# A change to a kernel

A Trainium2 kernel in raw Bass. Each change is traced through the code before it is run; then its result is given, and at the end why.

## The inputs

From the reference program:

~~~python
kernel_name = 'mk_seq_preln_d2_jaxref_r4_ba83b3'
~~~

The reference program's inputs, by name, type and shape:

~~~text
L0_attn_x: float32 [8, 512, 256]
L0_attn_Wq: float32 [256, 256]
L0_attn_Aq: float32 [256, 8]
L0_attn_Bq: float32 [8, 256]
L0_attn_Wk: float32 [256, 256]
L0_attn_Ak: float32 [256, 8]
L0_attn_Bk: float32 [8, 256]
L0_attn_Wv: float32 [256, 256]
L0_attn_Av: float32 [256, 8]
L0_attn_Bv: float32 [8, 256]
L0_attn_Wp: float32 [256, 256]
L0_ffn_gate_w: float32 [8, 256]
L0_ffn_gate_bank: float32 [8, 256, 512]
L0_ffn_up_bank: float32 [8, 256, 512]
L0_ffn_down_bank: float32 [8, 512, 256]
L1_attn_W_in: float32 [3072, 256]
L1_attn_b_in: float32 [3072]
L1_attn_W_out: float32 [256, 1024]
L1_attn_b_out: float32 [256]
L1_ffn_w_gate: float32 [704, 256]
L1_ffn_w_up: float32 [704, 256]
L1_ffn_w_down: float32 [256, 704]
~~~

## The kernel

This version passes the check below. Parts that the changes do not touch are left out, as marked.

~~~python
from contextlib import ExitStack
import math
import numpy as np
import concourse.bass as bass
from concourse import mybir
from concourse.alu_op_type import AluOpType as ALU
ACT = mybir.ActivationFunctionType
AX = mybir.AxisListType
F32, F16, BF16 = mybir.dt.float32, mybir.dt.float16, mybir.dt.bfloat16
I32, U32 = mybir.dt.int32, mybir.dt.uint32
P = 128
B, T, D = 8, 512, 256
N_TOK = B * T
N_TILES = N_TOK // P
QT = T // P
C = D // P
# ... lines 17 to 26 left out
W1_SCALE = 64.0
# ... lines 28 to 30 left out
SLOTS = N_TOK // P + E - 1
RAW_RING = 2
L1_PARTS = (SLOTS - 7) // 2
GU_LEN, DN_LEN = 2 * D // P * H0, H0 // P * D
H1 = 704
FP4_BLOCK = 16
# ... lines 37 to 44 left out
    def add(self, k=1):
# ... lines 46 to 54 left out
def wait(eng, sem, value):
    if isinstance(value, int) and value <= 0:
        return
    eng.wait_ge(sem, value)
def layernorm_stats(block, stats, s_bn, n_bn, s_st, s_sd):
    mv, sd = stats["mv"], stats["sd"]
    @block.vector
    def _(dve):
        for t in range(N_TILES):
            if n_bn:
                wait(dve, s_bn, n_bn - N_TILES + t + 1)
            dve.bn_aggr(mv[:, t, :], stats["bn"][:, t, :]).then_inc(s_st, 1)
        dve.wait_ge(s_st, N_TILES)
        dve.tensor_scalar(sd[:, :], mv[:, :, 1], EPS, None, ALU.add).then_inc(s_st, 1)
        dve.wait_ge(s_sd, 1)
        dve.reciprocal(stats["rstd"][:, :], sd[:, :]).then_inc(s_sd, 1)
    @block.scalar
    def _(act):
        act.wait_ge(s_st, N_TILES + 1)
        act.activation(sd[:, :], sd[:, :], ACT.Sqrt).then_inc(s_sd, 1)
def attention(block, layer, x_sb, stats, consts, w, sem, sb, banks, aside=None):
    LAG_T, LAG_HI, LAG_LO, LAG_PV, LAG_WA, LAG_WV = LAGS[layer]
    LAG_OUT = LAG_PV + 3
    L1 = layer == 1
    if L1:
# ... lines 80 to 82 left out
        AT_PROJ, YT_LAG = (55, 56, 57, 58), 1
    else:
        AT_1, AT_XT, AT_0 = (4, 8, 11, 14), (20, 22, 25, 26), (29, 32, 35, 38)
        AT_PROJ, YT_LAG = (57, 58, 60, 61), 3
# ... lines 87 to 94 left out
    PIECES = 12 if L1 else 4
    S, PT, W, ob = banks[0:2], banks[2:5], banks[5:7], banks[7]
    LOW = F16 if L1 else BF16
    ident_f, ident_b, ident_h, mask = consts["ident_f"], consts["ident_b"], consts["ident_h"], consts["mask"]
# ... lines 99 to 103 left out
    xn = sb(f"xn{layer}", [P, 2, D], F32)
# ... lines 105 to 124 left out
    s_max = sem("max_ready")
# ... lines 126 to 135 left out
    s_xn = sem("xn_ready")
# ... lines 137 to 140 left out
    s_y = sem("y_ready")
# ... lines 142 to 157 left out
        for _ in nxt:
# ... lines 159 to 164 left out
    TAIL = AT_PROJ[-1] + 1 + LAG_WV
# ... lines 166 to 180 left out
    def run(eng, prologue, slot, tallies, next_batch=lambda: None, besides=None):
        def batch(b, first, last):
            next_batch()
            for k in range(GROUPS):
                if first and besides:
                    besides(eng, k)
                slot(b, 0, k, last)
                if not first and k + GROUPS < TAIL:
                    slot(b, -1, k + GROUPS, False)
        prologue()
        batch(0, True, False)
        with eng.Fori(1, B - 1) as b:
            for t in tallies:
                t.enter(b - 1)
            batch(b, False, False)
        for t in tallies:
            t.leave(B - 2)
        batch(B - 1, False, True)
        for k in range(GROUPS, TAIL):
            slot(B - 1, 0, k, True)
    @block.tensor
    def _(pe):
# ... lines 203 to 230 left out
        def pv(b, h, g):
# ... lines 232 to 238 left out
            for i in GROUP_TILES[g]:
                o = ob[:, i * OW:(i + 1) * OW]
                for kt in range(i + 1):
                    hi, lo = p_hi[g][:, h % 2, off:off + P], p_lo[g][:, h % 2, off:off + P]
# ... lines 243 to 254 left out
        def fill(cur, off, kind, *a):
            b = cur + off
            bank, _ = work_banks.next(kind)
# ... lines 258 to 261 left out
            if kind == "stack":
# ... lines 263 to 265 left out
                rows = P if L1 else K0
# ... lines 267 to 285 left out
            elif kind == "piece":
                half, p = a
                if L1:
                    t, j = piece_parts(p)
                    cols = slice(t * 1024 + half * 512, t * 1024 + half * 512 + 512)
                    width = 512
                else:
                    j, width = p, 384
                    cols = slice(half * 384, half * 384 + 384)
                wait(pe, s_xnT, b * QT + j + 1)
                if L1:
                    terms = [(x, w_, c) for x, w_ in ((0, 0), (0, 1), (1, 0)) for c in range(C)]
# ... lines 298 to 346 left out
    def _(act):
# ... lines 348 to 358 left out
        def hi(b, h, g):
# ... lines 360 to 363 left out
        def take(kind, b, *a):
            bank, n = work_banks.next(kind)
            if kind == "stack":
# ... lines 367 to 369 left out
                rows = P if L1 else K0
                dst = stack[0:rows, h % 2, 0:2 * T] if r == 0 else stack[0:rows, h % 2, 2 * T:3 * T]
                src = W[bank][:, :].bitcast(LOW)[0:rows, 0:2 * T if r == 0 else T]
# ... lines 373 to 433 left out
        run(act, prologue, slot, [work_banks.t], besides=aside and aside[0])
    @block.vector
    def _(dve):
# ... lines 437 to 446 left out
        def lo(b, h, g):
# ... lines 448 to 477 left out
        def take(kind, b, *a):
            bank, n = work_banks.next(kind)
# ... lines 480 to 501 left out
            elif kind == "proj":
# ... lines 503 to 505 left out
                src = W[bank][:, 0:D]
# ... lines 507 to 518 left out
                              stats["mv"][:, bass.ds(tile, 1), 0], stats["rstd"][:, bass.ds(tile, 1)],
# ... lines 520 to 553 left out
        run(dve, prologue, slot, [work_banks.t], besides=aside and aside[1])
    @block.gpsimd
    def _(pool):
# ... lines 557 to 591 left out
        def rotate(b, half, p):
# ... lines 593 to 597 left out
            src = t_buf[:, p % 4, :].rearrange("p (h d) -> p h d", d=64)
# ... lines 599 to 652 left out
        run(pool, prologue, slot, [chain], besides=aside and aside[2])
class L1Weights:
    def __init__(self, nc, scope, sem, w_raw):
        self.sb = lambda name, shape, dt: scope.enter_context(nc.sbuf_tensor(name + "_sb", shape, dt, side="right"))
        self.w_raw = w_raw[:, :, :].rearrange("p r n -> p (r n)").rearrange("p (c n) -> p c n", c=C)
        self.w_out = self.sb("w_out1", [P, HEADS * DH1 // P, D], F32)
        self.bias = self.sb("bias1", [P, 3 * HEADS * DH1], F32)
# ... lines 660 to 666 left out
    def load_columns(self, sp, d, i, of):
        n = 3 * HEADS * DH1 // of
        cols = bass.ds(i * n, n)
# ... lines 670 to 681 left out
        for dst, src in rest:
            sp.dma_start(dst, src).then_inc(self.s_load, 16)
        self.loads += len(rest)
def l1_attention(nc, x_sb, stats, consts, pos, ys, l1, raw_scope, sem, psb, scope):
    banks = [scope.enter_context(nc.psum_tensor(f"a1_bank{i}", [P, 512], F32)) for i in range(8)]
    w_in = l1.sb("w_in1", [P, 2, C, 3 * HEADS * DH1], F16)
    w_raw, bias = l1.w_raw, l1.bias
    bn, mv, sd, rstd = (stats[k] for k in ("bn", "mv", "sd", "rstd"))
# ... lines 690 to 721 left out
        def _(dve):
            partial_stats(dve, 0)
            variances(dve, GROUP_A)
            for c in range(C):
                dve.wait_ge(s_hi, c + 1)
                dve.scalar_tensor_tensor(out=w_in[:, 1, c, :], in0=w_raw[:, c, :], scalar=W1_SCALE,
                                         in1=w_in[:, 0, c, :], op0=ALU.mult, op1=ALU.subtract)
            invert(dve, GROUP_A)
        @block.sync
        def _(sp):
            sp.wait_ge(l1.s_load, 16 * l1.loads)
        @block.gpsimd
        def _(pool):
            for t in range(QT):
                add_results(pool, t)
            pool.wait_ge(l1.s_bias, 16 * L1_PARTS)
            v = bias[:, 2 * HEADS * DH1:]
            pool.tensor_scalar(v, v, V_SCALE, 1.0, ALU.mult, ALU.mult).then_inc(s_scaled, 1)
        @block.scalar
        def _(act):
            act.wait_ge(l1.s_raw, 16 * L1_PARTS)
            for c in range(C):
                act.activation(w_in[:, 0, c, :], w_raw[:, c, :], ACT.Copy, scale=W1_SCALE).then_inc(s_hi, 1)
            roots(act, GROUP_A)
# ... lines 746 to 773 left out
def load_expert(sp, d, w_raw, s_raw, e):
    raw = w_raw[:, e % RAW_RING, 0:GU_LEN].rearrange("p (c m n) -> p c m n", c=C, m=2)
    for dst, src in ((raw[:, :, 0, :], d["L0_ffn_gate_bank"][e].rearrange("(c p) n -> p c n", p=P)),
                     (raw[:, :, 1, :], d["L0_ffn_up_bank"][e].rearrange("(c p) n -> p c n", p=P)),
                     (w_raw[:, e % RAW_RING, GU_LEN:].rearrange("p (c n) -> p c n", n=D),
                      d["L0_ffn_down_bank"][e].rearrange("(c p) n -> p c n", p=P))):
        sp.dma_start(dst, src).then_inc(s_raw[e % RAW_RING], 16)
def moe(nc, d, x_sb, stats, consts, pos, xs, raw, l1_scope, sem, tensors, s_ln):
    ys = nc.dram_tensor("sorted_results", (SLOTS * P, D), F32).ap()
    ident_f, ident_h = consts["ident_f"], consts["ident_h"]
    with ExitStack() as scope:
        sb = tensors(scope)
        w_gu = sb("w_gu", [P, 2, E, C, 2 * H0], F16)
        w_dn = sb("w_dn", [P, 2, E, H0 // P, D], F16)
# ... lines 788 to 795 left out
def moe_route(nc, d, x_sb, stats, ident_f, sem, sb, s_ln, xs, raw, w_gu, w_dn, pos, tile_expert, banks):
# ... lines 797 to 799 left out
    gate = sb("gate", [P, C, E], F32)
# ... lines 801 to 806 left out
    rows = sb("rows", [P, N_TILES, 2 * D], F16)
# ... lines 808 to 816 left out
    s_h = sem("h_ready")
# ... lines 818 to 839 left out
    after = range(ALONG, E * W_PIECES)
    with nc.Block() as block:
        layernorm_stats(block, stats, None, 0, *s_ln)
        @block.sync
        def _(sp):
            for dst, src in ((gate[:, :, :], d["gate_wT"].rearrange("(c p) e -> p c e", p=P)), (tri[:, :], d["tri"]),
                             (ones[:, :], d["ones"]), (rank[:, :], d["rank"]), (tile_no[:, :], d["tile_no"])):
                sp.dma_start(dst, src).then_inc(s_small, 16)
            for e in range(RAW_RING, E):
                sp.wait_ge(s_wlo, (e - RAW_RING + 1) * W_PIECES)
                load_expert(sp, d, w_raw, s_raw, e)
            sp.wait_ge(s_small, 80)
        @block.vector
        def _(dve):
# ... lines 854 to 864 left out
                    dve.tensor_scalar(h[:, t % H_RING, :], x_sb[:, t, :], stats["mv"][:, t, 0:1], stats["rstd"][:, t:t + 1],
                                      ALU.subtract, ALU.mult).then_inc(s_h, 1)
# ... lines 867 to 876 left out
            def step(ins):
                nonlocal n
                ins.then_inc(s_d, 1)
                n += 1
                dve.wait_ge(s_d, n)
# ... lines 882 to 907 left out
            src, dst, k = 2, 3, 1
            while k < E:
# ... lines 910 to 912 left out
                src, dst, k = dst, src, 2 * k
# ... lines 914 to 951 left out
        def _(act):
            def weights_high(k):
# ... lines 954 to 956 left out
                raw_, hi = cut(e, q, 0)
# ... lines 958 to 971 left out
        def _(pool):
            pool.wait_ge(s_pos, 1)
            for t in range(N_TILES):
                pool.wait_ge(s_rows, t + 1)
                pool.indirect_dma_start(xs[:, :], bass.IndirectOffsetOnAxis(ap=pos[:, t:t + 1], axis=0),
                                        rows[:, t, :], None).then_inc(s_scat, 16)
            pool.wait_ge(s_scat, 16 * N_TILES)
def moe_experts(nc, d, l1, ident_h, sem, sb, xs, ys, w_gu, w_dn, tile_expert, banks):
# ... lines 980 to 982 left out
    silu = sb("silu", [P, 2, H0], F32)
# ... lines 984 to 988 left out
    s_xt = sem("rows_transposed")
    s_xT = sem("xT_moe_ready")
    s_gu = sem("gate_up_ready")
    s_silu = sem("silu_ready")
    s_hid = sem("hidden_ready")
    s_hh = sem("hidden_high_ready")
    s_hl = sem("hidden_low_ready")
    s_ht = sem("hidden_transposed")
    s_hT = sem("hidT_ready")
    s_y = sem("down_ready")
# ... lines 999 to 1001 left out
    HEAD, TAIL = 6, SLOTS - 1
    assert TAIL - HEAD == 2 * L1_PARTS and HEAD == 6
    def run(eng, step):
        for s in range(-1, HEAD):
            step(s, s % 2, s // 2)
        with eng.Fori(0, (TAIL - HEAD) // 2) as i:
            step(i * 2 + HEAD, 0, i + HEAD // 2)
            step(i * 2 + HEAD + 1, 1, i + HEAD // 2)
        for s in range(TAIL, SLOTS + 3):
            step(s, s % 2, s // 2)
    def on(t):
        return not isinstance(t, int) or 0 <= t < SLOTS
    with nc.Block() as block:
        @block.sync
        def _(sp):
            def step(s, r, half):
                t = s + 1
                if on(t):
                    wait(sp, s_xt, t - 1)
                    sp.dma_start(x_in[:, 1 - r, :], xs[bass.ds(t * P, P), :]).then_inc(s_in[1 - r], 16)
                t = s - 3
                if on(t):
                    wait(sp, s_yc, t + 1)
                    sp.dma_start(ys[bass.ds(t * P, P), :], y[:, 1 - r, :]).then_inc(s_out[1 - r], 16)
# ... lines 1026 to 1038 left out
        def _(pe):
            def products(banks_, n, x, w, e):
                terms = [(a, b, c) for a, b in ((0, 0), (0, 1), (1, 0)) for c in range(n)]
                for k, (a, b, c) in enumerate(terms):
                    for bank, col, width in banks_:
                        ins = pe.matmul(bank[:, 0:width], x[:, a, c, :],
                                        w[:, b, bass.ds(e, 1), c, col:col + width].rearrange("p o n -> p (o n)"),
                                        start=k == 0, stop=k == len(terms) - 1)
                return ins
            def expert(t):
                return pe.value_load(tile_expert[0:1, bass.ds(t, 1)], min_val=0, max_val=E - 1)
            def step(s, r, half):
                t = s - 2
                if on(t):
                    wait(pe, s_hl, t + 1)
                    wait(pe, s_hT, t)
                    for part in range(2):
                        for c in range(HC):
                            col = (part * HC + c) * P
                            last = pe.transpose(HT[:, :].bitcast(F16)[:, col:col + P], hid_part[:, r, part, c * P:(c + 1) * P], ident_h[:, :])
                    last.then_inc(s_ht, 1)
                if on(s):
# ... lines 1061 to 1063 left out
                    products(((GATE[r], 0, H0), (UP[r], H0, H0)), C, xT[:, r, :, :, :], w_gu, e).then_inc(s_gu, 1)
                t = s + 1
                if on(t):
                    wait(pe, s_in[1 - r], 16 * (half + (r + 1) // 2 + 1))
                    wait(pe, s_xT, t)
                    for k in range(2 * C):
                        last = pe.transpose(XT[:, :].bitcast(F16)[:, k * P:(k + 1) * P], x_in[:, 1 - r, k * P:(k + 1) * P], ident_h[:, :])
                    last.then_inc(s_xt, 1)
                t = s - 2
                if on(t):
# ... lines 1074 to 1076 left out
                    products(((Y[r], 0, D),), HC, hidT[:, r, :, :, :], w_dn, e).then_inc(s_y, 1)
            run(pe, step)
        @block.scalar
        def _(act):
            def step(s, r, half):
                t = s - 1
                if on(t):
                    wait(act, s_hid, t + 1)
                    wait(act, s_ht, t - 1)
                    act.activation(hid_part[:, 1 - r, 0, :], hid[:, 1 - r, :], ACT.Copy).then_inc(s_hh, 1)
                t = s - 3
                if on(t):
                    wait(act, s_y, t + 1)
                    wait(act, s_out[1 - r], 16 * (half + (r - 3) // 2))
                    act.activation(y[:, 1 - r, :], Y[1 - r][:, 0:D], ACT.Copy, scale=1.0 / W_SCALE).then_inc(s_yc, 1)
                if on(s):
                    wait(act, s_gu, s + 1)
                    wait(act, s_hid, s - 1)
                    act.activation(silu[:, r, :], GATE[r][:, :], ACT.Silu, scale=1.0 / W_SCALE).then_inc(s_silu, 1)
                t = s + 1
                if on(t):
                    wait(act, s_xt, t + 1)
                    wait(act, s_gu, t - 1)
                    act.activation(xT[:, 1 - r, :, :, :].rearrange("p a c n -> p (a c n)"),
                                   XT[:, :].bitcast(F16)[:, 0:2 * D], ACT.Copy).then_inc(s_xT, 1)
            run(act, step)
        @block.vector
        def _(dve):
            def step(s, r, half):
                t = s - 1
                if on(t):
                    wait(dve, s_hh, t + 1)
                    dve.tensor_tensor(hid_part[:, 1 - r, 1, :], hid[:, 1 - r, :], hid_part[:, 1 - r, 0, :],
                                      ALU.subtract).then_inc(s_hl, 1)
                t = s - 2
                if on(t):
                    wait(dve, s_ht, t + 1)
                    wait(dve, s_y, t - 1)
                    dve.tensor_copy(hidT[:, r, :, :, :].rearrange("p a c n -> p (a c n)"),
                                    HT[:, :].bitcast(F16)[:, 0:2 * H0]).then_inc(s_hT, 1)
                if on(s):
                    wait(dve, s_silu, s + 1)
                    wait(dve, s_hl, s - 1)
                    dve.scalar_tensor_tensor(out=hid[:, r, :], in0=UP[r][:, :], scalar=1.0 / W_SCALE, in1=silu[:, r, :],
                                             op0=ALU.mult, op1=ALU.mult).then_inc(s_hid, 1)
            run(dve, step)
MAGIC = 1.5 * 2.0 ** 22
def blocks_of(a):
# ... lines 1125 to 1143 stand in the diff
    NP = len(PIECES)
# ... lines 1145 to 1151 stand in the diff
        y_bank = [scope.enter_context(nc.psum_tensor(f"y_bank{j}", [P, 512], F32)) for j in range(2)]
        with ExitStack() as inner, nc.Block() as block:
            isb = tensors(inner)
            raw = {"gate": isb("raw_gate", [P, RT * D], F32), "up": isb("raw_up", [P, RT * D], F32),
                   "down": isb("raw_down", [P, C * H1], F32)}
            quot = isb("w_quot", [P, 2, RT * D], F32)
# ... lines 1158 to 1164 stand in the diff
            MATRICES = (("gate", RT * D), ("up", RT * D), ("down", C * H1))
            s_raw = {m: sem(f"raw_{m}_loaded") for m in raw}
            s_q = sem("weight_quantized")
            s_step = sem("weight_step")
            s_near = sem("weight_sum_ready")
            s_round = sem("weight_rounded")
            s_wt = sem("weight_transposed")
            s_wT = sem("weightT_ready")
            units = [(m, i, None) for m in ("gate", "up") for i in range(RT)] + \
                    [("down", i, k) for i in range(C) for k in range(RT)]
            bank_of = [xt_bank, y_bank[0], y_bank[1]] + gu_bank
            layernorm_stats(block, stats, None, 0, *s_ln)
            @block.gpsimd
            def _(pool):
                for m in ("gate", "up"):
                    ins = pool.memset(raw[m][LAST:P, (RT - 1) * D:], 0.0)
                ins.then_inc(s_pad, 1)
            @block.sync
            def _(sp):
                for m in ("gate", "up"):
                    src = d[f"L1_ffn_w_{m}"]
                    full = (RT - 1) * P
                    sp.dma_start(raw[m][:, 0:(RT - 1) * D].rearrange("p (i k) -> p i k", k=D),
                                 src[0:full, :].rearrange("(i p) k -> p i k", p=P)).then_inc(s_raw[m], 16)
                    sp.dma_start(raw[m][0:LAST, (RT - 1) * D:], src[full:H1, :]).then_inc(s_raw[m], 16)
                sp.dma_start(raw["down"][:, :].rearrange("p (i k) -> p i k", k=H1),
                             d["L1_ffn_w_down"].rearrange("(i p) k -> p i k", p=P)).then_inc(s_raw["down"], 16)
            @block.vector
            def _(dve):
                n = 0
                def step(ins):
                    nonlocal n
                    ins.then_inc(s_step, 1)
                    n += 1
                    dve.wait_ge(s_step, n)
                def low(n_m):
                    m = MATRICES[n_m][0]
                    dve.wait_ge(s_wh, n_m + 1)
                    dve.tensor_tensor(part[m][:, 1, :], raw[m][:, :], part[m][:, 0, :], ALU.subtract).then_inc(s_wl, 1)
                dve.wait_ge(s_pad, 1)
                for n_m, (m, width) in enumerate(MATRICES):
                    dve.wait_ge(s_raw[m], 16 if m == "down" else 32)
                    if n_m >= 2:
                        dve.wait_ge(s_q, n_m - 1)
                    nb = width // FP4_BLOCK
# ... lines 1210 to 1238 stand in the diff
                def high(m):
                    act.wait_ge(s_q, ("gate", "up", "down").index(m) + 1)
# ... lines 1241 to 1261 stand in the diff
                    nb = width // FP4_BLOCK
                    q, e, sc = quot[:, n_m % 2, 0:width], magic[:, n_m % 2, 0:width], scale[:, n_m % 2, 0:nb]
                    pool.wait_ge(s_near, n_m + 1)
                    pool.tensor_tensor(q, q, e, ALU.subtract).then_inc(s_round, 1)
# ... lines 1266 to 1321 stand in the diff
            @block.tensor
# ... lines 1323 to 1340 stand in the diff
                            for k, (a, b, c) in enumerate(terms):
                                last = pe.matmul(gu_bank[j][:, 0:2 * (n1 - n0)], xqT[:, r, a, c, :],
                                                 w_gu[:, b, c, 2 * n0:2 * n1], start=k == 0, stop=k == len(terms) - 1)
                            last.then_inc(s_gu, 1)
# ... lines 1345 to 1460 stand in the diff
                    sp.wait_ge(s_res, t + 1)
                    sp.dma_start(token(out_view, t), token(x_sb, t)).then_inc(s_out, 16)
                sp.wait_ge(s_out, 16 * N_TILES)
def build(nc, d, out):
    with ExitStack() as ctx:
        def sem(name):
            return ctx.enter_context(nc.semaphore(name))
        def tensors(scope):
            return lambda name, shape, dt: scope.enter_context(nc.sbuf_tensor(name + "_sb", shape, dt))
        sb = tensors(ctx)
        x_sb = sb("x_sb", [P, N_TILES, D], F32)
        consts = {k: sb(k, [P, P], dt) for k, dt in
                  (("ident_f", F32), ("ident_b", BF16), ("ident_h", F16), ("mask", BF16))}
        stats = {"bn": sb("bn", [P, N_TILES, 6], F32), "mv": sb("mv", [P, N_TILES, 2], F32),
                 "sd": sb("sd", [P, N_TILES], F32), "rstd": sb("rstd", [P, N_TILES], F32)}
        x_view = d["L0_attn_x"].rearrange("b (t p) d -> p (b t) d", p=P)
        out_view = out.rearrange("b (t p) d -> p (b t) d", p=P)
        s_x = [sem(f"x_loaded{b}") for b in range(B)]
        s_w = sem("weights_loaded")
        s_lora = sem("lora_product")
        s_fold = sem("lora_folded")
        s_zeros, s_padded = sem("zeros_set"), sem("padding_zeroed")
        xs = nc.dram_tensor("sorted_rows", (SLOTS * P, 2 * D), F16).ap()
        pos = sb("pos", [P, N_TILES], I32)
        s_bn = sem("row_stats_taken")
        s_ln = [(sem(f"ln_stats{n}"), sem(f"ln_root{n}")) for n in range(4)]
        raw_scope = ctx.enter_context(ExitStack())
        raw = {"ring": tensors(raw_scope)("w_raw", [P, RAW_RING, GU_LEN + DN_LEN], F32),
               "loaded": [sem(f"expert_loaded{r}") for r in range(RAW_RING)]}
        with ExitStack() as scope:
            psb = tensors(scope)
            banks = [scope.enter_context(nc.psum_tensor(f"a0_bank{i}", [P, 512], F32)) for i in range(8)]
            w_in = psb("w_in0", [P, C, 3 * D], F32)
            w_out = psb("w_out0", [P, C, D], F32)
            zeros = psb("zeros", [P, 2 * D], F16)
            lora_a = psb("lora_a", [8, 3, D], F32)
            lora_b = psb("lora_b", [8, 3, D], F32)
            al_q = psb("al_q", [P, QT, HEADS, 6], BF16)
            al_k = psb("al_k", [P, QT, HEADS, 6], BF16)
            with nc.Block() as block:
                @block.vector
                def _(dve):
                    for t in range(N_TILES):
                        if t % QT == 0:
                            dve.wait_ge(s_x[t // QT], 16)
                        dve.bn_stats(stats["bn"][:, t, :], x_sb[:, t, :]).then_inc(s_bn, 1)
                layernorm_stats(block, stats, s_bn, N_TILES, *s_ln[0])
                @block.sync
                def _(sp):
                    for b in range(B):
                        sp.dma_start(x_sb[:, b * QT:(b + 1) * QT, :],
                                     x_view[:, b * QT:(b + 1) * QT, :]).then_inc(s_x[b], 16)
                @block.gpsimd
                def _(pool):
                    pool.memset(zeros[:, :], 0.0).then_inc(s_zeros, 1)
                    n = 0
                    for dst, src in ((w_in[:, :, :], d["w_in0"].rearrange("(c p) n -> p c n", p=P)),
# ... lines 1518 to 1520 left out
                                     (consts["ident_f"][:, :], d["ident_f"]), (consts["ident_b"][:, :], d["ident_b"]),
                                     (consts["ident_h"][:, :], d["ident_h"]), (consts["mask"][:, :], d["mask"]),
                                     (al_q[:, :, :, :], d["alibi_q"].rearrange("(t p) h n -> p t h n", p=P)),
                                     (al_k[:, :, :, :], d["alibi_k"].rearrange("(t p) h n -> p t h n", p=P))):
                        pool.dma_start(dst, src).then_inc(s_w, 16)
# ... lines 1526 to 1528 left out
                def _(pe):
                    pe.wait_ge(s_w, 160)
                    for m in range(3):
                        for c in range(C):
                            pe.matmul(banks[2 * m + c][:, 0:D], lora_b[:, m, c * P:(c + 1) * P], lora_a[:, m, :],
                                      start=True, stop=True).then_inc(s_lora, 1)
                @block.vector
                def _(dve):
                    for m in range(3):
                        for c in range(C):
                            dve.wait_ge(s_lora, 2 * m + c + 1)
                            cols = w_in[:, c, :].rearrange("p (f m n) -> p f m n", f=2, m=3)[:, :, m, :]
                            dve.scalar_tensor_tensor(
                                out=cols, in0=banks[2 * m + c][:, 0:D].rearrange("p (f n) -> p f n", f=2), scalar=2.0,
                                in1=cols, op0=ALU.mult, op1=ALU.add).then_inc(s_fold, 1)
                    dve.wait_ge(s_fold, 6)
                    for c in range(C):
                        q = w_in[:, c, :].rearrange("p (f m n) -> p f m n", f=2, m=3)[:, :, 0, :]
                        dve.tensor_scalar(q, q, 0.25, None, ALU.mult).then_inc(s_fold, 1)
# ... lines 1548 to 1551 left out
                def _(sp):
                    for e in range(RAW_RING):
                        load_expert(sp, d, raw["ring"], raw["loaded"], e)
                    sp.wait_ge(s_zeros, 1)
                    sp.dma_start(xs.rearrange("(s p) n -> p s n", p=P),
                                 zeros[:, :].unsqueeze(1).to_broadcast([P, SLOTS, 2 * D])).then_inc(s_padded, 16)
                    sp.wait_ge(s_padded, 16)
        with ExitStack() as l1_scope:
            ys, l1 = moe(nc, d, x_sb, stats, consts, pos, xs, raw, l1_scope, sem, tensors, s_ln[1])
# ... lines 1561 to 1563 left out
def host_constants():
    bf = mybir.dt.np(BF16)
    def three(v):
        v = v.astype(np.float32)
        hi = v.astype(bf)
# ... lines 1569 to 1616 left out
~~~

## The check

Each version is built for the chip and then run in the instruction-level simulator with its race detector on. The run must end, and the outputs must be finite and agree with the reference within bounds. A version can fail by a data race, a semaphore race, a deadlock, NaN or inf, wrong values, a read of memory that it has not written, or a refusal by the build. The simulator fills memory that was never written with NaN and refuses most reads of bytes that still belong to an earlier tile. The race detector takes semaphore waits and drains, with what follows from them, as order. Queue order serves between TensorE's matmuls and transposes, except in the row-tile case below; on another engine it does not order a compute instruction's write after an earlier compute instruction's read, whatever the distance. It also counts as data races, when nothing orders them, two engines on one PSUM bank and 32-partition quadrant, reads included; two matmuls from different row tiles of one tiling mode into one bank and quadrant; and two Pool instructions in which different Q7 cores both read or both write the same 16 partitions, the cores being counted from each operand's start partition. A wait on an engine's compute instruction covers its earlier compute instructions. Most reads of SBUF or PSUM bytes last written under another tensor's name are refused, padding included.

## Change 1, to the kernel above

~~~diff
--- before.py
+++ after.py
@@ -1125,19 +1125,19 @@
     return a.rearrange("p (b k) -> p b k", k=FP4_BLOCK)
 def per_block(a, rows=P):
     return a.unsqueeze(2).to_broadcast([rows, a.shape[1], FP4_BLOCK])
-def fp4_quotients(dve, src, scale, inv, xn, e, times=1.0):
+def fp4_quotients(dve, src, scale, inv, xn, e):
     return [
         lambda: dve.tensor_reduce(scale, blocks_of(src), AX.X, ALU.max, apply_absolute_value=True),
-        lambda: dve.tensor_scalar(scale, scale, 1.0 / 6.0, 1e-12 * times, ALU.mult, ALU.max),
+        lambda: dve.tensor_scalar(scale, scale, 1.0 / 6.0, 1e-12, ALU.mult, ALU.max),
         lambda: dve.reciprocal(inv, scale),
         lambda: dve.scalar_tensor_tensor(out=blocks_of(xn), in0=blocks_of(src), scalar=1.0 - 2.0 ** -24,
                                          in1=per_block(inv), op0=ALU.mult, op1=ALU.mult),
         lambda: dve.tensor_scalar(e.bitcast(I32), xn.bitcast(I32), 0x7F800000, None, ALU.bitwise_and),
         lambda: dve.tensor_scalar(e, e, 1.0, MAGIC, ALU.max, ALU.mult),
     ]
-QUOTIENT_STEPS = 6
+GRID_SHIFT = 2.0 ** 22
 def fp4_ffn(nc, d, x_sb, stats, consts, sem, tensors, s_ln, out_view):
-    ident_h = consts["ident_h"]
+    ident_f, ident_h = consts["ident_f"], consts["ident_h"]
     RT = -(-H1 // P)
     LAST = H1 - (RT - 1) * P
     PIECES = [(a, min(a + 256, H1)) for a in range(0, H1, 256)]
@@ -1145,7 +1145,8 @@
     with ExitStack() as scope:
         sb = tensors(scope)
         w_gu = sb("w_gu1", [P, 2, C, 2 * H1], F16)
-        w_dn = sb("w_dn1", [P, 2, RT, D], F16)
+        w_dn = sb("w_dn1", [P, RT, D], F32)
+        neg_mean = sb("neg_mean", [P, N_TILES], F32)
         gu_bank = [scope.enter_context(nc.psum_tensor(f"gu_bank{j}", [P, 512], F32)) for j in range(NP)]
         xt_bank = scope.enter_context(nc.psum_tensor("xt_bank", [P, 512], F32))
         ht_bank = scope.enter_context(nc.psum_tensor("ht_bank", [P, 1024], F32))
@@ -1158,7 +1159,7 @@
             magic = isb("w_magic", [P, 2, RT * D], F32)
             scale = isb("w_scale", [P, 2, RT * D // FP4_BLOCK], F32)
             inv = isb("w_inv", [P, RT * D // FP4_BLOCK], F32)
-            part = {m: isb(f"part_{m}", [P, 2, RT * D if m != "down" else C * H1], F16) for m in raw}
+            part = {m: isb(f"part_{m}", [P, 2, RT * D], F16) for m in ("gate", "up")}
             s_wh = sem("weight_high_ready")
             s_wl = sem("weight_low_ready")
             s_pad = sem("raw_padded")
@@ -1210,29 +1211,34 @@
                     q, e, sc = quot[:, n_m % 2, 0:width], magic[:, n_m % 2, 0:width], scale[:, n_m % 2, 0:nb]
                     for f in fp4_quotients(dve, raw[m][:, :], sc, inv[:, 0:nb], q, e):
                         step(f())
-                    step(dve.tensor_scalar(sc, sc, W1_SCALE, None, ALU.mult))
+                    if m != "down":
+                        step(dve.tensor_scalar(sc, sc, W1_SCALE, None, ALU.mult))
                     dve.tensor_tensor(q, q, e, ALU.add).then_inc(s_near, 1)
                     if n_m:
                         low(n_m - 1)
-                low(len(MATRICES) - 1)
+                dve.wait_ge(s_ln[1], 2)
+                dve.scalar_tensor_tensor(out=neg_mean[:, :], in0=stats["mv"][:, :, 0], scalar=-1.0, in1=stats["rstd"][:, :],
+                                         op0=ALU.mult, op1=ALU.mult)
             @block.tensor
             def _(pe):
                 for u, (m, i, k) in enumerate(units):
-                    pe.wait_ge(s_wl, ("gate", "up", "down").index(m) + 1)
+                    if k is None:
+                        pe.wait_ge(s_wl, ("gate", "up").index(m) + 1)
+                    else:
+                        pe.wait_ge(s_q, 3)
                     if u >= len(bank_of):
                         pe.wait_ge(s_wT, u - len(bank_of) + 1)
-                    bank = bank_of[u % len(bank_of)][:, :].bitcast(F16)
-                    for a in range(2):
-                        if k is None:
-                            rows = P if i < RT - 1 else LAST
+                    bank = bank_of[u % len(bank_of)]
+                    if k is None:
+                        rows = P if i < RT - 1 else LAST
+                        for a in range(2):
                             for c in range(C):
-                                last = pe.transpose(bank[:, (a * C + c) * rows:(a * C + c + 1) * rows],
+                                last = pe.transpose(bank[:, :].bitcast(F16)[:, (a * C + c) * rows:(a * C + c + 1) * rows],
                                                     part[m][0:rows, a, i * D + c * P:i * D + (c + 1) * P],
                                                     ident_h[0:rows, 0:rows])
-                        else:
-                            cols = P if k < RT - 1 else LAST
-                            last = pe.transpose(bank[0:cols, a * P:(a + 1) * P],
-                                                part[m][:, a, i * H1 + k * P:i * H1 + k * P + cols], ident_h[:, :])
+                    else:
+                        cols = P if k < RT - 1 else LAST
+                        last = pe.transpose(bank[0:cols, 0:P], raw[m][:, i * H1 + k * P:i * H1 + k * P + cols], ident_f[:, :])
                     last.then_inc(s_wt, 1)
             @block.scalar
             def _(act):
@@ -1241,21 +1247,20 @@
                     act.activation(part[m][:, 0, :], raw[m][:, :], ACT.Copy).then_inc(s_wh, 1)
                 high("gate")
                 for u, (m, i, k) in enumerate(units):
-                    if i == 0 and not k and m != "down":
-                        high("up" if m == "gate" else "down")
+                    if i == 0 and m == "gate":
+                        high("up")
                     act.wait_ge(s_wt, u + 1)
-                    bank = bank_of[u % len(bank_of)][:, :].bitcast(F16)
+                    bank = bank_of[u % len(bank_of)]
                     if k is None:
                         rows = P if i < RT - 1 else LAST
                         n0, n1 = next((a, b) for a, b in PIECES if a <= i * P < b)
                         col = 2 * n0 + (n1 - n0) * (m == "up") + i * P - n0
                         act.activation(w_gu[:, :, :, col:col + rows].rearrange("p a c n -> p (a c) n"),
-                                       bank[:, 0:2 * C * rows].rearrange("p (k n) -> p k n", k=2 * C),
+                                       bank[:, :].bitcast(F16)[:, 0:2 * C * rows].rearrange("p (k n) -> p k n", k=2 * C),
                                        ACT.Copy).then_inc(s_wT, 1)
                     else:
                         cols = P if k < RT - 1 else LAST
-                        act.activation(w_dn[0:cols, :, k, i * P:(i + 1) * P],
-                                       bank[0:cols, 0:2 * P].rearrange("p (a n) -> p a n", a=2), ACT.Copy).then_inc(s_wT, 1)
+                        act.activation(w_dn[0:cols, k, i * P:(i + 1) * P], bank[0:cols, 0:P], ACT.Copy).then_inc(s_wT, 1)
             @block.gpsimd
             def _(pool):
                 for n_m, (m, width) in enumerate(MATRICES):
@@ -1266,56 +1271,52 @@
                     pool.wait_ge(s_round, n_m + 1)
                     pool.tensor_tensor(blocks_of(raw[m][:, :]), blocks_of(q), per_block(sc), ALU.mult).then_inc(s_q, 1)
         sb = tensors(scope)
-        xa = sb("x_quot", [P, 2, D], F32)
-        xe = sb("x_magic", [P, 2, D], F32)
-        xs = sb("x_scale", [P, 2, D // FP4_BLOCK], F32)
-        xi = sb("x_inv", [P, D // FP4_BLOCK], F32)
-        xn = sb("x_norm", [P, D], F32)
-        xq = sb("x_q", [P, 2, D], F32)
-        xp = sb("x_part", [P, 2, 2, D], F16)
+        V = H1 + D
+        NB = V // FP4_BLOCK
+        AHEAD = 4
+        pair = sb("pair", [P, 2, V], F32)
+        quot = sb("pair_quot", [P, 2, V], F32)
+        magic = sb("pair_magic", [P, 2, V], F32)
+        scale = sb("pair_scale", [P, 2, NB], F32)
+        inv = sb("pair_inv", [P, 2, NB], F32)
+        dq = sb("pair_q", [P, 2, V], F32)
         xqT = sb("x_qT", [P, 2, 2, C, P], F16)
         silu = sb("silu1", [P, 2, H1], F32)
-        h = sb("h1", [P, 2, H1], F32)
-        ha = sb("h_quot", [P, 2, H1], F32)
-        he = sb("h_magic", [P, 2, H1], F32)
-        hs = sb("h_scale", [P, 2, H1 // FP4_BLOCK], F32)
-        hi = sb("h_inv", [P, H1 // FP4_BLOCK], F32)
-        hq = sb("h_q", [P, 2, H1], F32)
-        hp = sb("h_part", [P, 2, 2, H1], F16)
-        hqT = sb("h_qT", [P, 2, 2, RT * P], F16)
-        s_xh = sem("x_q_high_ready")
-        s_xl = sem("x_q_low_ready")
-        s_hh = sem("h_q_high_ready")
-        s_hl = sem("h_q_low_ready")
-        s_a = sem("x_quotient_step")
-        s_pa = sem("x_round_step")
-        s_xq = sem("x_quantized")
+        hqT = sb("h_qT", [P, 2, RT * P], F32)
+        s_xn = sem("x_norm_ready")
+        s_max = sem("pair_max_ready")
+        s_scale = sem("pair_scale_ready")
+        s_inv = sem("pair_inv_ready")
+        s_quot = sem("pair_quotients_ready")
+        s_magic = sem("pair_magic_ready")
+        s_near = sem("pair_sum_ready")
+        s_round = sem("pair_rounded")
+        s_dq = sem("pair_quantized")
         s_xt = sem("x_q_transposed")
-        s_xqT = sem("x_qT_ready")
+        s_xh = sem("x_qT_high_ready")
+        s_xl = sem("x_qT_low_ready")
         s_gu = sem("gate_up_piece_ready")
         s_silu = sem("silu_piece_ready")
         s_h = sem("h_piece_ready")
-        s_c = sem("h_quotient_step")
-        s_pc = sem("h_round_step")
-        s_hq = sem("h_quantized")
         s_ht = sem("h_q_transposed")
         s_hqT = sem("h_qT_ready")
         s_y = sem("ffn_out_ready")
         s_res = sem("x_final")
         s_out = sem("out_stored")
-        A_STEPS, C_STEPS = QUOTIENT_STEPS + 1, QUOTIENT_STEPS
-        HEAD, TAIL = 6, N_TILES - 4
+        HEAD, TAIL = 4, N_TILES - AHEAD
         assert (TAIL - HEAD) % 2 == 0
         def run(eng, step):
-            for s in range(-3, HEAD):
+            for s in range(-AHEAD, HEAD):
                 step(s, s % 2)
             with eng.Fori(0, (TAIL - HEAD) // 2) as i:
                 step(i * 2 + HEAD, 0)
                 step(i * 2 + HEAD + 1, 1)
-            for s in range(TAIL, N_TILES + 3):
+            for s in range(TAIL, N_TILES + 4):
                 step(s, s % 2)
         def on(t):
             return not isinstance(t, int) or 0 <= t < N_TILES
+        def columns(u):
+            return 0 if on(u) else H1, V if on(u + AHEAD) else H1
         def token(a, t):
             return a[:, bass.ds(t, 1), :].rearrange("p o d -> p (o d)")
         with nc.Block() as block:
@@ -1323,18 +1324,23 @@
             def _(pe):
                 PASSES = ((0, 0), (0, 1), (1, 0))
                 def step(s, r):
+                    t = s + 1
+                    if on(t):
+                        wait(pe, s_dq, t + 1)
+                        wait(pe, s_xl, t)
+                        for c in range(C):
+                            last = pe.transpose(xt_bank[:, c * P:(c + 1) * P],
+                                                dq[:, 1 - r, H1 + c * P:H1 + (c + 1) * P], ident_f[:, :])
+                        last.then_inc(s_xt, 1)
                     t = s - 3
                     if on(t):
-                        wait(pe, s_hl, t + 1)
+                        wait(pe, s_dq, t + AHEAD + 1)
                         wait(pe, s_hqT, t)
-                        for a in range(2):
-                            for k in range(RT):
-                                cols = P if k < RT - 1 else LAST
-                                last = pe.transpose(ht_bank[:, :].bitcast(F16)[0:cols, (a * RT + k) * P:(a * RT + k + 1) * P],
-                                                    hp[:, 1 - r, a, k * P:k * P + cols], ident_h[:, :])
+                        for k in range(RT):
+                            last = pe.transpose(ht_bank[:, k * P:(k + 1) * P], dq[:, 1 - r, k * P:(k + 1) * P], ident_f[:, :])
                         last.then_inc(s_ht, 1)
                     if on(s):
-                        wait(pe, s_xqT, s + 1)
+                        wait(pe, s_xl, s + 1)
                         for j, (n0, n1) in enumerate(PIECES):
                             wait(pe, s_h, s * NP - NP + j + 1)
                             terms = [(a, b, c) for a, b in PASSES for c in range(C)]
@@ -1345,116 +1351,103 @@
                     if on(t):
                         wait(pe, s_hqT, t + 1)
                         wait(pe, s_res, t - 1)
-                        terms = [(a, b, k) for a, b in PASSES for k in range(RT)]
-                        for n, (a, b, k) in enumerate(terms):
+                        for k in range(RT):
                             rows = P if k < RT - 1 else LAST
-                            last = pe.matmul(y_bank[1 - r][:, 0:D], hqT[0:rows, 1 - r, a, k * P:(k + 1) * P],
-                                             w_dn[0:rows, b, k, :], start=n == 0, stop=n == len(terms) - 1)
+                            last = pe.matmul(y_bank[1 - r][:, 0:D], hqT[0:rows, 1 - r, k * P:(k + 1) * P],
+                                             w_dn[0:rows, k, :], start=k == 0, stop=k == RT - 1)
                         last.then_inc(s_y, 1)
-                    t = s + 1
-                    if on(t):
-                        wait(pe, s_xl, t + 1)
-                        wait(pe, s_xqT, t)
-                        for k in range(2 * C):
-                            last = pe.transpose(xt_bank[:, :].bitcast(F16)[:, k * P:(k + 1) * P],
-                                                xp[:, 1 - r, k // C, (k % C) * P:(k % C + 1) * P], ident_h[:, :])
-                        last.then_inc(s_xt, 1)
                 run(pe, step)
             @block.scalar
             def _(act):
                 def step(s, r):
                     t = s + 1
                     if on(t):
-                        wait(act, s_xq, t + 1)
-                        wait(act, s_xt, t - 1)
-                        act.activation(xp[:, 1 - r, 0, :], xq[:, 1 - r, :], ACT.Copy).then_inc(s_xh, 1)
+                        wait(act, s_xt, t + 1)
+                        wait(act, s_gu, t * NP - NP)
+                        act.activation(xqT[:, 1 - r, 0, :, :].rearrange("p c n -> p (c n)"), xt_bank[:, 0:D],
+                                       ACT.Copy).then_inc(s_xh, 1)
                     t = s - 3
                     if on(t):
                         wait(act, s_ht, t + 1)
                         wait(act, s_y, t - 1)
-                        ht = ht_bank[:, :].bitcast(F16)[:, 0:2 * RT * P].rearrange("p (a n) -> p a n", a=2)
-                        act.activation(hqT[:, 1 - r, :, 0:(RT - 1) * P], ht[:, :, 0:(RT - 1) * P], ACT.Copy)
-                        act.activation(hqT[0:LAST, 1 - r, :, (RT - 1) * P:RT * P], ht[0:LAST, :, (RT - 1) * P:RT * P],
-                                       ACT.Copy).then_inc(s_hqT, 1)
-                    t = s - 2
-                    if on(t):
-                        wait(act, s_hq, t + 1)
-                        wait(act, s_ht, t - 1)
-                        act.activation(hp[:, r, 0, :], hq[:, r, :], ACT.Copy).then_inc(s_hh, 1)
+                        act.activation(hqT[:, 1 - r, :], ht_bank[:, 0:RT * P], ACT.Copy).then_inc(s_hqT, 1)
                     if on(s):
                         for j, (n0, n1) in enumerate(PIECES):
                             wait(act, s_gu, s * NP + j + 1)
                             wait(act, s_h, s * NP - 2 * NP + j + 1)
                             act.activation(silu[:, r, n0:n1], gu_bank[j][:, 0:n1 - n0], ACT.Silu,
                                            scale=1.0 / W1_SCALE).then_inc(s_silu, 1)
-                    t = s + 1
+                    u = s - 1
+                    if on(u) or on(u + AHEAD):
+                        lo, hi = columns(u)
+                        wait(act, s_quot, u + AHEAD + 1)
+                        act.activation(magic[:, 1 - r, lo:hi], quot[:, 1 - r, lo:hi], ACT.Abs, scale=GRID_SHIFT).then_inc(s_magic, 1)
+                    t = s + AHEAD
                     if on(t):
-                        wait(act, s_xt, t + 1)
-                        wait(act, s_gu, t * NP - NP)
-                        act.activation(xqT[:, 1 - r, :, :, :].rearrange("p a c n -> p (a c n)"),
-                                       xt_bank[:, :].bitcast(F16)[:, 0:2 * D], ACT.Copy).then_inc(s_xqT, 1)
+                        wait(act, s_quot, t - 1)
+                        act.activation(pair[:, r, H1:V], token(x_sb, t), ACT.Identity,
+                                       bias=neg_mean[:, bass.ds(t, 1)], scale=stats["rstd"][:, bass.ds(t, 1)]).then_inc(s_xn, 1)
                 run(act, step)
             @block.vector
             def _(dve):
                 def step(s, r):
-                    t = s + 1
-                    if on(t):
-                        wait(dve, s_xh, t + 1)
-                        dve.tensor_tensor(xp[:, 1 - r, 1, :], xq[:, 1 - r, :], xp[:, 1 - r, 0, :], ALU.subtract).then_inc(s_xl, 1)
-                    t = s - 2
-                    if on(t):
-                        wait(dve, s_hh, t + 1)
-                        dve.tensor_tensor(hp[:, r, 1, :], hq[:, r, :], hp[:, r, 0, :], ALU.subtract).then_inc(s_hl, 1)
-                    t = s - 3
-                    if on(t):
-                        wait(dve, s_y, t + 1)
-                        dve.scalar_tensor_tensor(out=token(x_sb, t), in0=y_bank[1 - r][:, 0:D], scalar=1.0 / W1_SCALE ** 2,
-                                                 in1=token(x_sb, t), op0=ALU.mult, op1=ALU.add).then_inc(s_res, 1)
-                    if on(s):
-                        for j, (n0, n1) in enumerate(PIECES):
+                    def product(j):
+                        if on(s):
+                            n0, n1 = PIECES[j]
                             wait(dve, s_silu, s * NP + j + 1)
-                            dve.tensor_tensor(h[:, r, n0:n1], silu[:, r, n0:n1], gu_bank[j][:, n1 - n0:2 * (n1 - n0)],
-                                              ALU.mult).then_inc(s_h, 1)
-                    t = s + 3
-                    a, c = [], []
-                    if on(t):
-                        wait(dve, s_xq, t - 1)
-                        a = [lambda: dve.tensor_scalar(xn[:, :], token(x_sb, t), stats["mv"][:, bass.ds(t, 1), 0],
-                                                       stats["rstd"][:, bass.ds(t, 1)], ALU.subtract, ALU.mult)]
-                        a += fp4_quotients(dve, xn[:, :], xs[:, 1 - r, :], xi[:, :], xa[:, 1 - r, :], xe[:, 1 - r, :])
-                    if on(s):
-                        wait(dve, s_hq, s - 1)
-                        wait(dve, s_h, s * NP + NP)
-                        c = fp4_quotients(dve, h[:, r, :], hs[:, r, :], hi[:, :], ha[:, r, :], he[:, r, :], W1_SCALE)
-                    for n in range(A_STEPS):
-                        if n < len(a):
-                            if n:
-                                wait(dve, s_a, t * A_STEPS + n)
-                            a[n]().then_inc(s_a, 1)
-                        if n < len(c):
-                            if n:
-                                wait(dve, s_c, s * C_STEPS + n)
-                            c[n]().then_inc(s_c, 1)
+                            dve.scalar_tensor_tensor(out=pair[:, r, n0:n1], in0=gu_bank[j][:, n1 - n0:2 * (n1 - n0)],
+                                                     scalar=1.0 / W1_SCALE, in1=silu[:, r, n0:n1],
+                                                     op0=ALU.mult, op1=ALU.mult).then_inc(s_h, 1)
+                    def x_low():
+                        t = s + 1
+                        if on(t):
+                            wait(dve, s_xh, t + 1)
+                            dve.tensor_tensor(xqT[:, 1 - r, 1, :, :].rearrange("p c n -> p (c n)"), xt_bank[:, 0:D],
+                                              xqT[:, 1 - r, 0, :, :].rearrange("p c n -> p (c n)"),
+                                              ALU.subtract).then_inc(s_xl, 1)
+                    def residual():
+                        t = s - 4
+                        if on(t):
+                            wait(dve, s_y, t + 1)
+                            dve.tensor_tensor(token(x_sb, t), y_bank[r][:, 0:D], token(x_sb, t), ALU.add).then_inc(s_res, 1)
+                    u = s - 1
+                    n = u + AHEAD
+                    if not (on(u) or on(u + AHEAD)):
+                        product(0), product(1), product(2), x_low(), residual()
+                        return
+                    lo, hi = columns(u)
+                    b0, b1 = lo // FP4_BLOCK, hi // FP4_BLOCK
+                    sc, q, e = scale[:, 1 - r, b0:b1], quot[:, 1 - r, lo:hi], magic[:, 1 - r, lo:hi]
+                    if on(u):
+                        wait(dve, s_h, u * NP + NP)
+                    if on(u + AHEAD):
+                        wait(dve, s_xn, n + 1)
+                    src = pair[:, 1 - r, lo:hi]
+                    dve.tensor_reduce(sc, blocks_of(src), AX.X, ALU.max, apply_absolute_value=True).then_inc(s_max, 1)
+                    x_low()
+                    wait(dve, s_max, n + 1)
+                    dve.tensor_scalar(sc, sc, 1.0 / 6.0, 1e-12, ALU.mult, ALU.max).then_inc(s_scale, 1)
+                    product(0)
+                    wait(dve, s_scale, n + 1)
+                    dve.reciprocal(inv[:, 1 - r, b0:b1], sc).then_inc(s_inv, 1)
+                    product(1)
+                    wait(dve, s_inv, n + 1)
+                    dve.scalar_tensor_tensor(out=blocks_of(q), in0=blocks_of(src), scalar=1.0 - 2.0 ** -24,
+                                             in1=per_block(inv[:, 1 - r, b0:b1]), op0=ALU.mult, op1=ALU.mult).then_inc(s_quot, 1)
+                    product(2)
+                    residual()
+                    wait(dve, s_magic, n + 1)
+                    dve.scalar_tensor_tensor(out=q, in0=e, scalar=1.5 * GRID_SHIFT, in1=q,
+                                             op0=ALU.max, op1=ALU.add).then_inc(s_near, 1)
+                    wait(dve, s_near, n + 1)
+                    dve.scalar_tensor_tensor(out=q, in0=e, scalar=1.5 * GRID_SHIFT, in1=q,
+                                             op0=ALU.max, op1=ALU.subtract).then_inc(s_round, 1)
+                    wait(dve, s_round, n + 1)
+                    wait(dve, s_xt, min(n - 1, N_TILES) if isinstance(n, int) else n - 1)
+                    wait(dve, s_ht, n - 5)
+                    dve.scalar_tensor_tensor(out=blocks_of(dq[:, 1 - r, lo:hi]), in0=blocks_of(q), scalar=-1.0,
+                                             in1=per_block(sc), op0=ALU.mult, op1=ALU.mult).then_inc(s_dq, 1)
                 run(dve, step)
-            @block.gpsimd
-            def _(pool):
-                def round_to_grid(t, xn, e, scale, dst, s_step, s_done):
-                    pool.tensor_tensor(xn, xn, e, ALU.add).then_inc(s_step, 1)
-                    wait(pool, s_step, t * 2 + 1)
-                    pool.tensor_tensor(xn, xn, e, ALU.subtract).then_inc(s_step, 1)
-                    wait(pool, s_step, t * 2 + 2)
-                    pool.tensor_tensor(blocks_of(dst), blocks_of(xn), per_block(scale), ALU.mult).then_inc(s_done, 1)
-                def step(s, r):
-                    t = s + 3
-                    if on(t):
-                        wait(pool, s_a, t * A_STEPS + A_STEPS)
-                        wait(pool, s_xl, t - 1)
-                        round_to_grid(t, xa[:, 1 - r, :], xe[:, 1 - r, :], xs[:, 1 - r, :], xq[:, 1 - r, :], s_pa, s_xq)
-                    if on(s):
-                        wait(pool, s_c, s * C_STEPS + C_STEPS)
-                        wait(pool, s_hl, s - 1)
-                        round_to_grid(s, ha[:, r, :], he[:, r, :], hs[:, r, :], hq[:, r, :], s_pc, s_hq)
-                run(pool, step)
             @block.sync
             def _(sp):
                 with sp.Fori(0, N_TILES) as t:
~~~

### Trace

1. Hunks in order.
- `fp4_quotients` loses `times`; `GRID_SHIFT` replaces `QUOTIENT_STEPS`; `ident_f` is added.
- `w_dn` becomes F32 `[P, RT, D]`; new `neg_mean`.
- `part` keeps only gate and up.
- Weight DVE: no `W1_SCALE` for down, `low(2)` removed, `neg_mean` written after `s_ln[1] >= 2`.
- Weight PE and ACT: down is transposed in fp32 from `raw["down"]` after `s_q >= 3`; `high("down")` removed.
- Main block: merged buffers `pair, quot, magic, dq` of width V and `scale, inv` of width NB; new semaphores; `HEAD, TAIL = 4, 28`; steps -4 to 35.
- PE, ACT and DVE steps rewritten; Pool block removed.

2. Constants. H1=704, RT=6, LAST=64, NP=3, V=960, NB=60, AHEAD=4. Unit u = s-1 holds hidden u in columns 0:704 and x tile u+4 in 704:960, slot `1-r` = u%2. Units run u=-4..31, n=0..35, so `s_max` to `s_dq` reach n+1 after unit n. Inside the loop s=4..27, so u is 3..26 and u+4 at most 30: full columns are right. PSUM is unchanged at 3+1+2+2 = 8 banks.

3. Weight block, deadlock? `low(0)` needs `s_wh` 1, from `high("gate")` after `s_q` 1. `low(1)` runs at n_m=2 and needs `s_wh` 2; `high("up")` is issued at u=0 (`i == 0 and m == "gate"`) and needs `s_q` 2, which Pool gives after `s_near` 2. PE's down units wait `s_q >= 3`, which follows Pool's last write of `raw["down"]`. No cycle forms. Down transposes write `bank[0:cols, 0:P]` in fp32 from fp32 with `ident_f`, and ACT reads exactly that range; bank reuse keeps the `s_wT` wait.

4. `neg_mean`. It reads `mv` and `rstd`; `dve.wait_ge(s_ln[1], 2)` is `s_sd` after Sqrt (1) and reciprocal (2), and covers the earlier `bn_aggr`. The write carries no increment and is first read by ACT in the next block. The passing code hands data across blocks with last writes unwaited too (nothing waits for the 0.25 scaling of `w_in` in `build`), and `stats["rstd"]` crosses the same boundary; the block boundary itself is the order here, and its mechanism is not printed, so no fault is charged.

5. Are `s_near` and `s_round` reused? The names are rebound by fresh `sem("pair_sum_ready")`, `sem("pair_rounded")`, starting at 0. The first block's closures are traced inside the first `with`. `quot, magic, scale, inv` are new tensors, each written before being read in the unit chain.

6. x transposes. PE at s, t=s+1, waits `s_dq >= t+1`. Tile t's x part is unit t-4, n=t, slot t%2 = `1-r`. Correct. `xt_bank` is last read by DVE `x_low` of t-1 (`s_xl >= t`), which waited `s_xh >= t`, so ACT's read is covered. ACT and DVE both read `xt_bank`, ordered by `wait(dve, s_xh, t + 1)`; ACT's next read follows `s_xt`, which follows `s_xl`.

7. `xqT` overwrite. ACT waits `s_gu >= t*NP-NP`, all matmuls of tile t-2. DVE's read of the high part of t-2 precedes those matmuls (`s_xl >= s+1`). DVE's low write follows `s_xh`, so inherits the order.

8. h transposes read `dq[:, 1-r, 0:768]`, which runs 64 columns into the x part. Hidden t is n=t+4, wait `s_dq >= t+5`, slot t%2 = (s-3)%2 = `1-r`. For t=28..31, columns 704:768 hold x of tiles 30 or 31, written earlier under the same name and finite; rows 64:128 of k=5 are skipped by `rows = LAST`. All 128 partitions of `ht_bank[:, 0:768]` are written, so ACT's whole read is initialised; each 128-column fp32 output lies in one bank.

9. `dq` overwrite at n. Unit n-2 has x tile n-2, needing `s_xt >= n-1`, and hidden n-6, needing `s_ht >= n-5`. Both waits match; at n=35 the cap is 32. Reachable? DVE step s has n=s+3 and needs `s_ht >= s-2`, the transpose of t=s-3 in PE step s, which needs `s_dq >= s+2` (DVE step s-2) and `s_hqT >= s-3`. `s_xt >= s+2` is PE step s first part, needing `s_dq >= s+2` and `s_xl >= s+1` (DVE step s-1). No cycle.

10. In-step cycle? DVE `x_low` needs ACT's first instruction, needing `s_xt` above. `product(0)` needs silu, gate matmuls of s, `s_xl >= s+1`, `s_h` of s-1: all earlier. ACT's three silus precede Abs, which waits `s_quot` n+1, issued before `product(2)`. PE piece j waits only on tile s-1's `s_h`. ACT `xn` for t=s+4 waits `s_quot >= s+3`, already passed. `residual` of s-4 needs the down matmul of PE step s-1, which waits `s_res >= t-1`. All met.

11. `pair` overwrites. ACT writes `pair[:, r, H1:V]` for tile t; slot t%2's previous x is unit n=t-2, last read by the quotient, `s_quot >= t-1`. Closed. DVE `product` at step s writes `pair[:, r, hidden]`; its last readers are DVE step s-1's reduce and quotient, same engine. DVE waited `s_magic` in step s-1, which follows `s_quot`, and later `s_near`. Ordered.

12. `scale`, `quot`, `magic`, `inv` overwrites. The reduce at n writes `sc` in slot n%2, last read by the `dq` instruction of unit n-2. In unit n-1 DVE waited `s_max >= n` on a later own instruction, which covers it; the same covers `q` and `inv`. ACT's Abs at n waits `s_quot` n+1, later than the `s_round` reads of n-2. ACT reads `q` before DVE rewrites it, via `s_magic`. `silu` overwrite waits `s_h` of s-2; `gu_bank` reads by ACT then DVE follow `s_silu`.

13. `x_sb`. `residual` writes tile s-4, which ACT read at step s-8, covered by the `s_xn` wait. `y_bank[r]` at t=s-4 is t%2, the bank PE wrote as `1-r` at s=t+3. Residuals run to t=31 at s=35, where the early-return branch still calls `residual()`; `s_res` reaches 32.

14. Values. Old: e = max(2^exp,1)·1.5·2^22, whose ulp is 2^exp/2: steps 0.5 below 2, 1 in [2,4), 2 in [4,8). New: e = max(|q|·2^22, 1.5·2^22). For |q|<2 the ulp is 0.5, for [2,4) it is 1, for [4,6] it is 2. Is e itself a multiple of its ulp? It is an fp32, so yes, and q' = fl(e+q), e-q' = -round(q), times -1 and `sc`. Binade crossings: |q|·2^22 ± q crosses only within about 2^-22 relative of 2 or 4, which is rare. Exact ties may round differently since e's parity varies; these need q exactly on a midpoint, which is rare. Scales: `w_gu` ×64, silu and `product` each ÷64, down unscaled, residual a plain add. Consistent. `x*rstd + neg_mean` differs from `(x-mean)*rstd` by rounding, which can flip a few quantisation decisions.

15. Legality and space. Each DVE instruction has at most one PSUM input. fp32 transposes and fp32 matmuls load their own weights. New main buffers are about 4×7680 + 5632 + 6144 bytes, smaller than those removed.

16. Weighing. No race, cycle or unwritten read was found. The riskiest access is the `dq` overwrite against PE's 768-column read, closed by `wait(dve, s_ht, n - 5)`. Residual risk lies in rounding flips at fp4 boundaries and the unincremented `neg_mean`. A pass is forecast.

Verdict before the run: it passes the check (chance of passing: 70 in 100).

### Result

The version passed the check.

## Why change 1 passed

A near version failed with a data race:

~~~text
RaceCondition: Single-core race (core 0)
WRITE(pair_scale_sb) without proper synchronization with prior op READ(pair_scale_sb) which is DVE instruction #3394, but this WRITE is only synchronized with DVE instructions through #3393.
[cut]
~~~

From that version to this one:

~~~diff
--- before.py
+++ after.py
@@ -1276,8 +1276,8 @@
         AHEAD = 4
         pair = sb("pair", [P, 2, V], F32)
-        quot = sb("pair_quot", [P, V], F32)
-        magic = sb("pair_magic", [P, V], F32)
-        scale = sb("pair_scale", [P, NB], F32)
-        inv = sb("pair_inv", [P, NB], F32)
+        quot = sb("pair_quot", [P, 2, V], F32)
+        magic = sb("pair_magic", [P, 2, V], F32)
+        scale = sb("pair_scale", [P, 2, NB], F32)
+        inv = sb("pair_inv", [P, 2, NB], F32)
         dq = sb("pair_q", [P, 2, V], F32)
         xqT = sb("x_qT", [P, 2, 2, C, P], F16)
@@ -1382,5 +1382,5 @@
                         lo, hi = columns(u)
                         wait(act, s_quot, u + AHEAD + 1)
-                        act.activation(magic[:, lo:hi], quot[:, lo:hi], ACT.Abs, scale=GRID_SHIFT).then_inc(s_magic, 1)
+                        act.activation(magic[:, 1 - r, lo:hi], quot[:, 1 - r, lo:hi], ACT.Abs, scale=GRID_SHIFT).then_inc(s_magic, 1)
                     t = s + AHEAD
                     if on(t):
@@ -1418,5 +1418,5 @@
                     lo, hi = columns(u)
                     b0, b1 = lo // FP4_BLOCK, hi // FP4_BLOCK
-                    sc, q, e = scale[:, b0:b1], quot[:, lo:hi], magic[:, lo:hi]
+                    sc, q, e = scale[:, 1 - r, b0:b1], quot[:, 1 - r, lo:hi], magic[:, 1 - r, lo:hi]
                     if on(u):
                         wait(dve, s_h, u * NP + NP)
@@ -1430,9 +1430,9 @@
                     product(0)
                     wait(dve, s_scale, n + 1)
-                    dve.reciprocal(inv[:, b0:b1], sc).then_inc(s_inv, 1)
+                    dve.reciprocal(inv[:, 1 - r, b0:b1], sc).then_inc(s_inv, 1)
                     product(1)
                     wait(dve, s_inv, n + 1)
                     dve.scalar_tensor_tensor(out=blocks_of(q), in0=blocks_of(src), scalar=1.0 - 2.0 ** -24,
-                                             in1=per_block(inv[:, b0:b1]), op0=ALU.mult, op1=ALU.mult).then_inc(s_quot, 1)
+                                             in1=per_block(inv[:, 1 - r, b0:b1]), op0=ALU.mult, op1=ALU.mult).then_inc(s_quot, 1)
                     product(2)
                     residual()
~~~

The exposed place is the DVE scratch carried from one unit to the next. The last instruction of unit n writes `dq` and reads `per_block(sc)` and `blocks_of(q)`. The next DVE instruction is the `tensor_reduce` of unit n+1, which writes `sc`. Its waits, `s_h` and `s_xn`, reach only instructions issued before that read, and no DVE wait on `s_dq` exists.

In the near version `scale` is `[P, NB]`, so both touch the same bytes. The message names adjacent instructions: a write of `pair_scale_sb` synchronized "through #3393" against the read at #3394, which is the `dq` instruction, the one read of `sc` that no wait covers before the next reduce, since `wait(dve, s_round, n + 1)` covers the one before it.

The deciding rules come from the check's statement: off TensorE, queue order does not order a compute instruction's write after an earlier compute instruction's read, and a wait on an engine's compute instruction covers its earlier compute instructions. With `scale[:, 1 - r, b0:b1]` the reduce of unit n writes slot n%2, last read by the `dq` instruction of unit n-2. `wait(dve, s_max, n + 1)` in unit n-1 waits on a later DVE instruction and covers that read. Doubling `quot`, `magic` and `inv` was likely not needed, as the same wait falls inside the unit before their writes; not run.

On a chip. No chip run of this version is shown, and a pass in the simulator leaves that open.

The trace in hindsight. The forecast was right. Step 12 decided it: the reduce at n writes slot n%2, and `s_max >= n`, waited in unit n-1, covers the `dq` read of unit n-2. The near version's race is the reduce at n against the `dq` read of unit n-1, with one slot. One claim in step 14 is false: exact ties do not round differently. Below 1.5 `e` is the old constant, and at the midpoints 1.75, 2.5, 3.5 and 5 the value |q|·2^22 is an even multiple of its ulp, as the old `e` was.

Step 4 rested on a guess about the block boundary and on an analogy with passing code; the run shows that the checker accepts `neg_mean` without an increment. The rounding doubts of steps 14 and 16 are settled for the test inputs only. Step 15 gave a partial space sum; the build accepted the layout.

To carry over. When a multi-step VectorE chain runs once per loop trip on shared scratch, compare the last reads of one trip with the first write of the next: either a wait on a compute instruction at or after that read, or an explicit drain, stands between them, or the buffer alternates slots so that a wait or drain in the trip between covers it.
